# A change to a kernel

A Trainium2 kernel in raw Bass. Each change is traced through the code before it is run; then its result is given, and at the end why.

## The inputs

From the reference program:

~~~python
kernel_name = 'mk_decoder_preln_d2_seqx_r4_db0a2b'
~~~

The reference program's inputs, by name, type and shape:

~~~text
x: float32 [16, 112, 256]
ctx_1024: float32 [16, 375, 256]
mask_Bx1xSxS2_if1: int32 [16, 1, 112, 375]
mask_Bx1xSxS2_bk0: bool [16, 1, 112, 375]
L0_attn_qkv_w: float32 [3072, 256]
L0_attn_z_w: float32 [1024, 256]
L0_attn_b_w: float32 [8, 256]
L0_attn_a_w: float32 [8, 256]
L0_attn_conv_w: float32 [3072, 1, 4]
L0_attn_dt_bias: float32 [8]
L0_attn_A_log: float32 [8]
L0_attn_norm_w: float32 [128]
L0_attn_out_w: float32 [256, 1024]
L0_xattn_Wv: float32 [256, 256]
L0_xattn_Wk: float32 [256, 256]
L0_xattn_Wq: float32 [256, 256]
L0_xattn_Wo: float32 [256, 256]
L0_xattn_bo: float32 [256]
L0_ffn_gate_w: float32 [8, 256]
L0_ffn_gate_b: float32 [8]
L0_ffn_expert_w: float32 [8, 256, 256]
L0_ffn_expert_b: float32 [8, 256]
L1_attn_Wq: float32 [256, 256]
L1_attn_Wk: float32 [256, 256]
L1_attn_Wv: float32 [256, 256]
L1_xattn_Wq: float32 [256, 256]
L1_xattn_bq: float32 [256]
L1_xattn_Wk: float32 [256, 256]
L1_xattn_bk: float32 [256]
L1_xattn_Wv: float32 [256, 256]
L1_xattn_bv: float32 [256]
L1_xattn_Wo: float32 [256, 256]
L1_xattn_bo: float32 [256]
L1_ffn_w1_w: float32 [1024, 256]
L1_ffn_w1_s: float32 [1024]
L1_ffn_w2_w: float32 [1024, 256]
L1_ffn_w2_s: float32 [1024]
L1_ffn_h1_w: float32 [1024, 1024]
L1_ffn_h1_s: float32 [1024]
L1_ffn_h2_w: float32 [1024, 1024]
L1_ffn_h2_s: float32 [1024]
L1_ffn_w3_w: float32 [256, 1024]
L1_ffn_w3_s: float32 [256]
~~~

## The kernel

This version passes the check below. Parts that the changes do not touch are left out, as marked.

~~~python
from contextlib import ExitStack
import numpy as np
import concourse.bass as bass
from concourse import mybir
F32 = mybir.dt.float32
BF16 = mybir.dt.bfloat16
I32 = mybir.dt.int32
U8 = mybir.dt.uint8
ACT = mybir.ActivationFunctionType
ALU = mybir.AluOpType
AXX = mybir.AxisListType.X
B, T, D = 16, 112, 256
S2 = 375
KD = D // 128
G = 4
GT = G * T
NG = B // G
HEADS, DK = 8, 128
TAPS = 4
XH, XD = 16, 16
CK = 125
NC = S2 // CK
EXPERTS = 8
HID = 1024
HT = HID // 128
QT = HT // 2
# ... lines 27 to 32 stand in the diff
PAIRS = T // PAIR
HALF = BLOCK // 2
NEAR, MID, FAR = PAIR, 2 * PAIR, 3 * PAIR
AHEAD = 8
RINGS = 9
SMALL_DONE = 2 * HALF + 2
UNITS = HEADS * NG
ALL = B * HEADS
LN_GDN, LN_MOE, LN_ATTN, LN_FFN = 0, 4, 8, 12
SIGNALS = """
w_first kq_w0 kq_w1 vz_w0 vz_w1 w_moe w_x1 w_ffn x_in0 x_in1 x_in2 x_in3 c_ident c_ba c_gdn setup_dve setup_act setup_pool out_done hidden_w0 hidden_w1
ln ln_rstd xn lnT lnT_act lnT_dve
ba ba_in soft_plus gates
zeros proj_kq tap_kq conv_kq proj_vz tap_v conv_v cum_ps cum_w cum_in0 cum_in1 logs kk tanh sz gamma gam kq N0 QG vtok W0
# ... lines 47 to 53 stand in the diff
"""
def nth(unit, per, n=0):
    return unit * per + n + 1
class Box:
    pass
def p3(ap):
# ... lines 60 to 64 left out
def heads_of(ap):
    return ap.rearrange("p (h t) -> p h t", h=XH)
def memory(nc, ctx):
    k = Box()
    def sb(name, shape, dt=F32):
        return ctx.enter_context(nc.sbuf_tensor(name, shape, dt))
    k.x = sb("x", [T, B, D])
    k.ident = sb("ident", [128, 128])
# ... lines 73 to 84 left out
    k.gdn_out_w = sb("gdn_out_w", [128, HEADS, D])
    k.xw = [{n: sb(f"x{n}{l}", [128, KD, D]) for n in ("q", "k", "v", "o")} for l in range(2)]
    k.xb_row = [sb(f"xo_bias{l}", [128, D]) for l in range(2)]
    k.xb_col = sb("xb_col", [128, 3, KD])
    k.q_keep = sb("q_keep", [128, 4])
    k.k_keep = sb("k_keep", [128, 4])
    k.k_bias = sb("k_bias", [128, 4])
# ... lines 92 to 98 stand in the diff
    k.expert_b = sb("expert_b", [EXPERTS, D])
    k.attn_w = sb("attn_w", [128, KD, 3 * D])
    k.w12 = sb("w12", [128, 2, KD, HID])
    k.hw = [sb(f"h{n}_w", [128, HT, HID]) for n in (1, 2)]
    k.w3 = sb("w3", [128, HT, D])
    k.hid_s = sb("hid_s", [128, 4, HT])
    k.w3_s = sb("w3_s", [T, D])
# ... lines 106 to 109 left out
    k.xn = sb("xn", [T, G, D])
    k.xT = sb("xT", [128, KD, GT])
    k.big_a = sb("big_a", [128, HT, GT])
    k.big_b = sb("big_b", [128, HT, GT])
    k.silu = sb("silu", [128, 2, GT])
    k.small = sb("small", [T, 16, G * EXPERTS])
    k.soft = sb("soft", [128, G, T])
    mixed = sb("mixed", [128, GT])
    k.soft_max = sb("soft_max", [T, 4, G])
    k.ps = ctx.enter_context(nc.psum_tensor("ps", [128, 8, 512], F32))
# ... lines 120 to 124 left out
    k.On = k.xn[:, 0:2, :].rearrange("p a b -> p (a b)")
# ... lines 126 to 175 left out
    k.PTx = [room(NC * T, 0) for _ in range(8)]
    k.even = late[96:128, taken[0] - 8 * NC * T:taken[0]]
    k.mask_W = [room(NC * T, 0, I32, CK) for _ in range(2)]
    k.Kx = [room(2 * KD * S2, 1).rearrange("p (z k t) -> p z k t", z=2, k=KD)]
    k.Vx = [room(NC * XH * 32, 1).rearrange("p (c h d) -> p c h d", c=NC, h=XH) for _ in range(2)]
    k.Kx.append(room(2 * KD * S2, 1).rearrange("p (z k t) -> p z k t", z=2, k=KD))
# ... lines 182 to 190 stand in the diff
    k.PTs = k.big_a[0:T, 4, :]
    def cut(ap, n, words):
        return [ap[:, i * words:(i + 1) * words] for i in range(n)]
    flat_kq = kq_w[:, :, :].rearrange("p a b -> p (a b)")
    silu = k.silu[:, :, :].rearrange("p a b -> p (a b)")
# ... lines 196 to 215 left out
        ins = dve.bn_stats(k.stats[:, j, :], k.x[:, first + j, :])
# ... lines 217 to 219 left out
        ins = dve.bn_aggr(k.mean_var[:, j, :], k.stats[:, j, :])
# ... lines 221 to 226 left out
        ins = dve.tensor_scalar(k.xn[:, j, :], k.x[:, first + j, :], k.mean_var[:, j, 0:1], k.rstd[:, j:j + 1],
                                ALU.subtract, ALU.mult)
# ... lines 229 to 238 left out
        ins = pe.transpose(k.ps[:, bank, j * T:(j + 1) * T], k.xn[:, j, c * 128:(c + 1) * 128], k.ident[0:T, 0:T])
    ins.then_inc(s["lnT"], 1)
def ln_copy(eng, k, s, n, c, bank, dst, done):
    eng.wait_ge(s["lnT"], nth(n, KD, c))
    if done == "lnT_act":
        eng.activation(dst, k.ps[:, bank, 0:GT], ACT.Copy).then_inc(s[done], 1)
    else:
        eng.tensor_copy(dst, k.ps[:, bank, 0:GT]).then_inc(s[done], 1)
# ... lines 247 to 265 left out
        ins = dve.bn_stats(stats[:, q, :], k.x[:, q, :])
# ... lines 267 to 269 left out
        ins = dve.bn_aggr(mean_var[:, q, :], stats[:, q, :])
# ... lines 271 to 281 left out
        ins = dve.tensor_scalar(start_xn(k, g)[:, j, :], k.x[:, q, :], mean_var[:, q, 0:1], rstd[:, q:q + 1],
                                ALU.subtract, ALU.mult)
# ... lines 284 to 291 left out
def start_dve_gate_out(dve, k, s):
# ... lines 293 to 297 left out
    dve.scalar_tensor_tensor(k.gate_rows[:, 1], t2.rearrange("p s h -> p h s"), -1.0,
                             k.decay[:, :].unsqueeze(2).to_broadcast([T, HEADS, B]), ALU.mult, ALU.mult).then_inc(s["gates"], 1)
def start_dve_bias(dve, k, s):
# ... lines 301 to 303 left out
    dve.scalar_tensor_tensor(k.gate_rows[:, 0], bb.rearrange("p s h -> p h s"), -1.0,
                             k.ps[0:T, 6, 0:ALL].rearrange("p (h s) -> p h s", h=HEADS), ALU.mult, ALU.subtract).then_inc(s["gates"], 1)
# ... lines 306 to 310 left out
def start_act_cum(act, k, s):
    act.wait_ge(s["cum_ps"], 1)
    act.activation(k.cum_rows, k.ps[0:ALL, 5, 0:T], ACT.Copy).then_inc(s["setup_act"], 1)
# ... lines 314 to 320 left out
def start_pe_turn(pe, k, s, g):
    pe.wait_ge(s["xn"], g + 1)
    if g >= 2:
        pe.wait_ge(s["lnT_act"], g - 1)
        pe.wait_ge(s["lnT_dve"], g - 1)
# ... lines 326 to 329 left out
def start_pe_gates(pe, k, s, g):
    if g == 0:
        pe.wait_ge(s["c_ba"], 48)
    pe.wait_ge(s["lnT_act"], g + 1)
    pe.wait_ge(s["lnT_dve"], g + 1)
# ... lines 335 to 340 left out
def start_act_copy(act, k, s, g):
    for c, done in enumerate(("lnT_act", "lnT_dve")):
        act.wait_ge(s["lnT"], nth(g, KD, c))
        act.activation(k.gdn_xT[:, g, c, :], k.ps[:, turn_banks(g)[c], 0:GT], ACT.Copy).then_inc(s[done], 1)
def start_act_soft_plus(act, k, s):
# ... lines 346 to 352 left out
    act.activation(t1, t1, ACT.Ln, bias=1.0).then_inc(s["soft_plus"], 1)
    act.wait_ge(s["soft_plus"], 3)
    act.activation(bb, bb, ACT.Ln, bias=1.0).then_inc(s["soft_plus"], 1)
# ... lines 356 to 376 left out
def invert_half_row(dve, k, s, h, t):
# ... lines 378 to 385 left out
    else:
        dve.wait_ge(s["tri"], first)
        tmp = k.tri_tmp[:, 0:2 * t * t].rearrange("p (e c m) -> p e c m", e=2, c=t)
        dve.tensor_tensor(tmp, N[:, :, 0:t, t].unsqueeze(2).to_broadcast([128, 2, t, t]), inverse[:, :, 0:t, 0:t],
                          ALU.mult).then_inc(s["tri"], 1)
        dve.wait_ge(s["tri"], first + 1)
        dve.tensor_reduce(inverse[:, :, 0:t, t], tmp, AXX, ALU.add).then_inc(s["tri"], 1)
def join_halves(dve, k, s, h, part):
    first = SMALL_DONE * h + 2 * HALF - 3 + 2 * part
    N = k.NI[:, 0:BLOCK * BLOCK].rearrange("p (m t) -> p t m", m=BLOCK)
# ... lines 396 to 399 left out
    if part == 0:
        rows, cols, to = inverse[:, 0:HALF, 0:HALF], N[:, HALF:, 0:HALF], between
    else:
        rows, cols, to = between, inverse[:, HALF:, HALF:].rearrange("p n t -> p t n"), inverse[:, 0:HALF, HALF:]
    dve.wait_ge(s["tri"], first)
    dve.tensor_tensor(tmp, rows.unsqueeze(2).to_broadcast(shape), cols.unsqueeze(1).to_broadcast(shape), ALU.mult).then_inc(s["tri"], 1)
# ... lines 406 to 411 left out
def join(eng, k, s, h, part):
# ... lines 413 to 416 left out
    def product(rows, cols):
        eng.tensor_tensor(tmp, halves(rows).unsqueeze(2).to_broadcast([128, HALF, BLOCK, BLOCK]),
                          cols.rearrange("p (a b) -> p a b", a=BLOCK).unsqueeze(1).to_broadcast([128, HALF, BLOCK, BLOCK]),
                          ALU.mult).then_inc(s["pair"], 1)
# ... lines 421 to 437 left out
def gdn_pe(pe, k, s):
    ps = k.ps
# ... lines 440 to 467 left out
    def values(f, slot):
# ... lines 469 to 474 left out
        elif slot == 8:
            if is_late(f - 1):
                pe.wait_ge(s["N0"], UNITS)
                pe.wait_ge(s["sz"], f)
            elif f >= 2:
                pe.wait_ge(s["gdn_x"], f - 1)
# ... lines 481 to 486 left out
    def solve(u, part):
        h, g = u // NG, u % NG
        M, R = k.M[u % 2], k.R[u % 2]
        if part == "M":
            pe.wait_ge(s["N0"], u + 1)
            pe.wait_ge(s[f"dn_in{h % 2}"], 192 * (h // 2 + 1))
            if is_late(u):
                pe.wait_ge(s["QG"], UNITS)
# ... lines 495 to 527 left out
    def out_of(u):
        pe.wait_ge(s["R_sum"], u + 1)
        pe.wait_ge(s["W0"], u + 1)
        if u:
            pe.wait_ge(s["On"], u)
# ... lines 533 to 536 left out
    def tail(u, slot):
        if slot == 2:
            pe.wait_ge(s["On"], u + 1)
            pe.wait_ge(s["sz"], min(u + 2, UNITS))
            if is_late(u):
                pe.wait_ge(s["gdn_x"], u)
# ... lines 543 to 545 left out
        elif slot == 4:
            pe.wait_ge(s["gated"], u + 1)
            if u:
                pe.wait_ge(s["gdn_x"], u)
# ... lines 550 to 611 left out
    for u in range(UNITS - AHEAD, UNITS):
# ... lines 613 to 620 left out
        else:
            pe.wait_ge(s["sz"], UNITS)
# ... lines 623 to 639 left out
def gdn_act(act, k, s):
    ps = k.ps
    def keys(a, slot):
# ... lines 643 to 645 left out
        if slot == 0:
            act.wait_ge(s["proj_kq"], 2 * a + 1)
            act.activation(kT, ps[:, k_bank, 0:GT], ACT.Copy, scale=k.taps[:, h, 1, TAPS - 1:TAPS]).then_inc(s["tap_kq"], 1)
        elif slot == 2:
            act.wait_ge(s["proj_kq"], 2 * a + 2)
            act.activation(qT, ps[:, q_bank, 0:GT], ACT.Copy, scale=k.taps[:, h, 0, TAPS - 1:TAPS]).then_inc(s["tap_kq"], 1)
# ... lines 652 to 656 left out
    def values(f, slot):
        h = f // NG
        if slot == 6:
            act.wait_ge(s["proj_vz"], 2 * f + 1)
            act.activation(k.vT, ps[:, 3, 0:GT], ACT.Copy, scale=k.taps[:, h, 2, TAPS - 1:TAPS]).then_inc(s["tap_v"], 1)
        elif slot == 8:
            act.wait_ge(s["proj_vz"], 2 * f + 2)
            act.activation(k.zT, ps[:, gate_z_bank(f), 0:GT], ACT.Tanh, scale=0.5).then_inc(s["tanh"], 1)
        elif slot == 13:
# ... lines 666 to 668 left out
            act.activation(k.W0[f % 2], ps[0:T, 3, 0:G * DK], ACT.Copy).then_inc(s["W0"], 1)
    def solve(u, part):
        if part == "R":
# ... lines 672 to 674 left out
            act.activation(k.R[u % 2], p3(ps[0:T, 7, 0:GT]), ACT.Copy).then_inc(s["R"], 1)
        elif part == "A":
# ... lines 677 to 679 left out
            act.activation(k.A[0:FAR], four(ps[0:FAR, 5, 0:G * FAR])[:, :, NEAR:], ACT.Copy).then_inc(s["A"], 1)
    def squares(u):
        act.wait_ge(s["O"], u + 1)
        for j in range(G):
            ins = act.activation(k.On[:, j * DK:(j + 1) * DK], ps[0:T, 6, j * DK:(j + 1) * DK], ACT.Square, scale=DK ** -0.5,
                                 accum_out=k.var_eps[:, j:j + 1])
        ins.then_inc(s["squares"], 1)
    def scale_out(u):
# ... lines 688 to 690 left out
        ins.then_inc(s["On"], 1)
# ... lines 692 to 749 left out
def gdn_dve(dve, k, s):
    ps = k.ps
    def other_taps(h, n, bank, dst, tapped, done, at):
        dve.wait_ge(s[tapped[0]], tapped[1])
        for i in range(1, TAPS):
            dve.scalar_tensor_tensor(p3(dst)[:, :, i:], p3(ps[:, bank, 0:GT])[:, :, 0:T - i],
                                     k.taps[:, h, n, TAPS - 1 - i:TAPS - i], p3(dst)[:, :, i:], ALU.mult, ALU.add).then_inc(s[done], 1)
            if i < TAPS - 1:
                dve.wait_ge(s[done], at + i)
    def keys(a, slot):
# ... lines 760 to 766 left out
        elif slot == 4:
# ... lines 768 to 773 left out
            dve.tensor_tensor(p3(k.N0[a % RINGS]), p3(ps[0:T, k_bank, 0:GT]), k.gam[a % 2], ALU.mult).then_inc(s["N0"], 1)
        elif slot == 10:
# ... lines 776 to 779 left out
            dve.tensor_tensor(p3(k.QG[a % RINGS]), p3(ps[0:T, q_bank, 0:GT]), k.gam[a % 2], ALU.mult).then_inc(s["QG"], 1)
    def values(f, slot):
# ... lines 782 to 784 left out
        elif slot == 9:
# ... lines 786 to 788 left out
            dve.scalar_tensor_tensor(k.sz[f % 2], k.zT, 1.0, ps[:, gate_z_bank(f), 0:GT], ALU.add, ALU.mult).then_inc(s["sz"], 1)
    def solve(u, part):
        y_ps = four(ps[0:FAR, 5, 0:G * FAR])
        if part == "M":
# ... lines 793 to 795 left out
            dve.tensor_tensor(k.M[u % 2], four(ps[0:T, matrix_bank(u), 0:G * FAR]),
                              k.off_blocks[:, 0:FAR].unsqueeze(1).to_broadcast([T, G, FAR]), ALU.mult).then_inc(s["M"], 1)
# ... lines 798 to 806 left out
    def tail(u, slot):
        g = u % NG
        if slot == 3:
            dve.wait_ge(s["oT"], u + 1)
            if u == 0:
                dve.wait_ge(s["setup_dve"], 1)
            dve.scalar_tensor_tensor(k.oT, ps[:, 4, 0:GT], k.norm_w[:, 0:1], k.sz[u % 2], ALU.mult, ALU.mult).then_inc(s["gated"], 1)
        elif slot == 5:
# ... lines 815 to 820 left out
            ins.then_inc(s["gdn_x"], 1)
    def rows(h, ts):
# ... lines 823 to 837 left out
    for a in range(1, AHEAD + 1):
# ... lines 839 to 855 left out
        if a == 2:
            dve.tensor_scalar(k.norm_w[:, :], k.norm_w[:, :], -0.5, None, ALU.mult).then_inc(s["setup_dve"], 1)
# ... lines 858 to 913 left out
    for slot in (3, 5):
        if slot == 5:
            dve.memset(k.even, EVEN).then_inc(s["setup_dve"], 1)
            mask_weights(dve, k, s, 0, 0)
        tail(UNITS - 1, slot)
def gdn_pool(pool, k, s):
    def logs(a):
# ... lines 921 to 925 left out
        pool.tensor_tensor(cum, cum, k.gate_rows[:, 0, h, G * g:G * g + G].unsqueeze(2).to_broadcast([T, G, T]), ALU.add).then_inc(s["logs"], 1)
        pool.wait_ge(s["logs"], 2 * a + 1)
        pool.tensor_scalar(cum, cum, 0.0, None, ALU.min).then_inc(s["logs"], 1)
    def gammas(a):
# ... lines 930 to 932 left out
        pool.tensor_tensor(k.gam[a % 2], p3(k.gamma), k.minus_upto[:, :].unsqueeze(1).to_broadcast([T, G, T]), ALU.mult).then_inc(s["gam"], 1)
    def root(u):
        pool.wait_ge(s["squares"], u + 1)
# ... lines 936 to 970 left out
def gdn_sp(sp, k, s, a):
    def cumulative(unit):
# ... lines 973 to 977 left out
        sp.dma_start(k.cum[unit % 2], k.cum_d[h, G * g:G * g + G].unsqueeze(0).to_broadcast([T, G, T])).then_inc(s[f"cum_in{unit % 2}"], 16)
# ... lines 979 to 1033 left out
    def weights(name, h):
# ... lines 1035 to 1039 left out
    for u in range(-AHEAD, UNITS):
# ... lines 1041 to 1058 left out
        if is_unit(f) and f % NG == 0 and 1 <= f // NG < HEADS - 1:
            sp.wait_ge(s["proj_vz"], 2 * f)
            weights("vz", f // NG + 1)
# ... lines 1062 to 1070 left out
QUADS = 4
RING = 8
POOL_BANKS = 6
LN_NEXT = (LN_MOE, LN_FFN)
def is_sequence(c):
    return 0 <= c < B
def quad_at(step):
    return step // QUADS, step % QUADS
def score_bank(Q, r):
# ... lines 1080 to 1085 stand in the diff
    n = l * B + seq
    sp.dma_start(k.ctx[n % 2][:, :, 0:S2], a["ctxT"][seq]).then_inc(s[f"ctx{n % 2}"], 16)
    if n >= 2:
        sp.wait_ge(s["mask"], n - 1)
    sp.dma_start(k.mask_raw[l][n % 2], a[f"mask{l}"][seq]).then_inc(s[f"mask_in{n % 2}"], 16)
    if n >= 2:
        sp.wait_ge(s["mask_W"], n - 1)
    sp.dma_start(k.maskT_raw[l][n % 2], a[f"maskT{l}"][seq]).then_inc(s[f"mask_in{n % 2}"], 16)
def cross_sp(sp, k, s, a, l):
    base = l * B
    if l == 0:
        sp.wait_ge(s["proj_kq"], 2 * UNITS)
        sp.wait_ge(s["proj_vz"], 2 * UNITS)
        cross_in_sp(sp, k, s, a, 0, 0)
        sp.wait_ge(s["O"], UNITS)
# ... lines 1101 to 1103 left out
    for seq in range(2 if l == 0 else 0, B):
        sp.wait_ge(s["v_proj"], base + seq - 1)
        cross_in_sp(sp, k, s, a, l, seq)
def cross_head_pe(pe, k, s, l, part):
    ps, w, n = k.ps, k.xw[l], l * B
# ... lines 1109 to 1134 left out
def cross_head_act(act, k, s, l, part):
# ... lines 1136 to 1145 left out
    elif part == 2:
        act.activation(k.Vx[n % 2][0:CK + 1, 2, :, 0:XD], heads_of(k.ps[0:CK + 1, HEAD_V, KD * T:KD * T + D]), ACT.Copy).then_inc(s["V"], 1)
# ... lines 1148 to 1151 left out
def cross_norm_act(act, k, s, l, seq, bank):
    n = l * B + seq
    act.wait_ge(s["xnT"], n + 1)
    act.activation(k.xT[:, :, 0:T], k.ps[:, bank, 0:KD * T].rearrange("p (k t) -> p k t", k=KD), ACT.Copy).then_inc(s["xT"], 1)
def cross_keys_act(act, k, s, l, seq, m, bank):
    n = l * B + seq
    act.wait_ge(s["k_proj"], 2 * n + m + 1)
    if n >= 2:
        act.wait_ge(s["ST"], XH * (n - 1))
    for z in range(2):
        bias = k.k_bias[:, 2 * m + z:2 * m + z + 1] if l else k.k_keep[:, 2 + z:3 + z]
        act.activation(k.Kx[n % 2][:, z, m, :], k.ps[:, bank, 0:S2], ACT.Identity, scale=k.k_keep[:, z:z + 1],
                       bias=bias).then_inc(s["k_sb"], 1)
def cross_queries_act(act, k, s, l, seq, bank):
    n = l * B + seq
    act.wait_ge(s["q_proj"], n + 1)
    if n >= 2:
        act.wait_ge(s["S"], XH * (n - 1))
        act.wait_ge(s["qx"], QUADS * (n - 1))
    for z in range(2):
# ... lines 1172 to 1175 left out
        else:
            for m in range(KD):
                ins = act.activation(k.Qz[n % 2][:, z, m, :], k.ps[:, bank, m * T:(m + 1) * T], ACT.Identity, scale=keep,
                                     bias=k.q_bias[:, 2 * m + z:2 * m + z + 1])
    ins.then_inc(s["qz"], 1)
def cross_head_dve(dve, k, s, l, part):
    if part == 0 and l == 0:
        dve.wait_ge(s["w_first"], W_FIRST)
        dve.wait_ge(s["gdn_x"], UNITS - NG + 1)
        cross_norm_dve(dve, k, s, 0, 0, 0)
        dve.wait_ge(s["R_ps"], UNITS)
        dve.wait_ge(s["proj_vz"], 2 * UNITS)
        dve.memset(k.neg_max, 0.0)
        for p in range(2):
            dve.memset(k.Vx[p][96:, :, :, XD:], float(S2)).then_inc(s["setup_dve"], 1)
            dve.wait_ge(s["setup_dve"], 2 + p)
            ins = dve.memset(k.Vx[p][0:CK, :, :, XD:], 1.0)
        ins.then_inc(s["setup_dve"], 1)
        dve.wait_ge(s["setup_dve"], 4)
# ... lines 1195 to 1210 left out
def mask_weights(dve, k, s, l, seq):
    n = l * B + seq
    dve.wait_ge(s[f"mask_in{n % 2}"], 32 * (n // 2 + 1))
    if n >= 2:
        dve.wait_ge(s["weights"], 3 * QUADS * (n - 1))
        dve.wait_ge(s["weights0"], QUADS * (n - 1))
# ... lines 1217 to 1220 left out
def cross_norm_dve(dve, k, s, l, seq, part):
# ... lines 1222 to 1230 left out
    else:
# ... lines 1232 to 1234 left out
        dve.tensor_scalar(k.c_xn, k.x[:, seq, :], k.mean_var[:, 0, 0:1], k.c_rstd[:, :], ALU.subtract, ALU.mult).then_inc(s["c_xn"], 1)
# ... lines 1236 to 1239 left out
def cross_pe(pe, k, s, l):
    ps, w, base = k.ps, k.xw[l], l * B
    last = QUADS * (base + B) - 1
    def scores(seq, q):
        n, m, z = base + seq, q // 2, q % 2
        Q = 4 * n + q
        if q == 0:
            pe.wait_ge(s["k_sb"], 4 * n + 2)
            pe.wait_ge(s["qz"], n + 1)
            if n == B:
                pe.wait_ge(s["V"], 2 * n + 1)
        elif q == 1:
            pe.wait_ge(s["V"], 2 * n + 1)
            if n == B:
                pe.wait_ge(s["attn_x"], 2 * NG)
        elif q == 2:
            pe.wait_ge(s["k_sb"], 4 * n + 4)
        if seq == 0 and q == 1:
            pe.wait_ge(s["k_sb"], 4 * n + 4)
        for r in range(4):
            if Q == 0 and r == 1:
                pe.wait_ge(s["k_sb"], 4)
            if r < 2 and Q:
                pe.wait_ge(s["max"], 4 * Q - 1 + r)
            elif r >= 2 and Q >= 2:
                pe.wait_ge(s["exp"], 4 * Q - 9 + r)
            rows = slice(32 * r, 32 * r + 32)
            pe.matmul(ps[0:T, score_bank(Q, r), 0:S2], k.Qz[n % 2][rows, z, m, :], k.Kx[n % 2][rows, z, m, :],
                      start=True, stop=True).then_inc(s["S"], 1)
    def maxima(seq, q):
        Q = 4 * (base + seq) + q
        pe.wait_ge(s["max"], 4 * Q + 4)
        if Q:
            pe.wait_ge(s["exp"], 4 * Q - 1)
        pe.transpose(ps[:, turned_bank(Q, 0), NC * T:(NC + 1) * T], k.neg_max[:, q % 2, :], k.ident[0:T, 0:T]).then_inc(s["max_T"], 1)
    def turned(seq, q):
# ... lines 1276 to 1278 left out
        if Q:
            pe.wait_ge(s["exp"], 4 * Q)
        if Q < last:
            pe.wait_ge(s["max"], 4 * Q + 6)
        for c in range(NC):
            for r in range(4):
                rows = slice(32 * r, 32 * r + 32)
                ins = pe.matmul(ps[0:CK, turned_bank(Q, r), c * T:(c + 1) * T], k.Kx[n % 2][rows, z, m, c * CK:(c + 1) * CK],
                                k.Qx[Q % 2][rows, :], start=True, stop=True)
                if c == NC - 1:
                    ins.then_inc(s["ST"], 1)
    def apply(seq, q):
        n = base + seq
        Q = 4 * n + q
        pe.wait_ge(s["weights0"], Q + 1)
        pe.wait_ge(s["weights"], 3 * (Q + 1))
# ... lines 1295 to 1319 stand in the diff
        ins.then_inc(s["k_proj"], 1)
    def norm_turn(seq):
        n = base + seq
        pe.wait_ge(s["V"], 2 * n)
        pe.wait_ge(s["c_xn"], n + 1)
        for c in range(KD):
            ins = pe.transpose(ps[:, 7, c * T:(c + 1) * T], k.c_xn[:, c * 128:(c + 1) * 128], k.ident[0:T, 0:T])
        ins.then_inc(s["xnT"], 1)
    def values(n, c, at):
        rows = CK + c // 2
        for i in range(KD):
            ins = pe.matmul(ps[0:rows, 7, at:at + D], k.ctx[n % 2][:, i, c * CK:c * CK + rows],
                            w["v"][:, i, :], start=(i == 0), stop=(i == KD - 1))
        return ins
    def queries(seq):
        n = base + seq
# ... lines 1336 to 1342 left out
    def values_01(seq):
        n = base + seq
        if seq:
            pe.wait_ge(s["k_sb"], 4 * n + 4)
            if seq >= 2:
                pe.wait_ge(s["c_x"], n - 1)
            values(n, 0, 0)
        values(n, 1, D).then_inc(s["v_proj"], 1)
    def values_first():
        if l == 0:
            pe.wait_ge(s["gdn_x"], UNITS)
# ... lines 1354 to 1391 stand in the diff
        n = base + seq
        if q == 0 and is_sequence(seq):
            keys(seq, 1)
        elif q == 1 and is_sequence(seq):
            values_01(seq)
        elif q == 2 and is_sequence(seq + 1):
            queries(seq + 1)
        elif q == 3 and is_sequence(seq + 1):
            keys(seq + 1, 0)
        elif (seq, q) == (B - 1, 2):
# ... lines 1402 to 1408 stand in the diff
            gating_pe(pe, k, s, 0, 4)
    def late(seq, q):
        n = base + seq
        if q == 0 and is_sequence(seq - 2):
# ... lines 1413 to 1424 stand in the diff
        ago, a_q = quad_at(step - 2)
        if step == 1:
            values_first()
        if is_sequence(seq):
            scores(seq, q)
        if is_sequence(before):
            maxima(before, b_q)
        if step:
            early(seq, q)
        if is_sequence(before):
            turned(before, b_q)
        if (seq, q) == (B, 1):
            pe.wait_ge(s["exp"], (l + 1) * B * XH)
            if l == 0:
                expert_pe(pe, k, s, 0, 0)
            else:
                pe.wait_ge(s["w_ffn"], 64)
                pe.wait_ge(s["lnT_dve"], LN_FFN + KD)
# ... lines 1443 to 1463 left out
def cross_act(act, k, s, l):
    ps, base = k.ps, l * B
    def weights(seq, q, r):
        Q = 4 * (base + seq) + q
        act.wait_ge(s["ST"], 4 * Q + r + 1)
        if Q == 0 and r == 0:
            act.wait_ge(s["setup_dve"], 5)
        if Q >= 2:
            act.wait_ge(s["PV"], Q - 1)
        act.activation(k.PTx[(4 * Q + r) % RING][0:CK], ps[0:CK, turned_bank(Q, r), 0:NC * T], ACT.Exp).then_inc(s["exp"], 1)
    def queries(seq):
        n = base + seq
        cross_queries_act(act, k, s, l, seq, 7)
        if n >= 2:
            act.wait_ge(s["PV"], 4 * (n - 1))
        act.activation(k.Vx[n % 2][0:CK + 1, 2, :, 0:XD], heads_of(ps[0:CK + 1, 7, KD * T:KD * T + D]), ACT.Copy).then_inc(s["V"], 1)
    def values_01(seq):
        n = base + seq
        act.wait_ge(s["v_proj"], n + 1)
        act.activation(k.Vx[n % 2][0:CK, 0:2, :, 0:XD], ps[0:CK, 7, :].rearrange("p (c h d) -> p c h d", c=2, h=XH),
                       ACT.Copy).then_inc(s["V"], 1)
    def middle(seq, q):
# ... lines 1486 to 1503 stand in the diff
        n = base + seq
        if q == 0 and seq and is_sequence(seq):
            cross_keys_act(act, k, s, l, seq, 1, 7)
        elif q == 1 and is_sequence(seq):
            values_01(seq)
        elif l and (seq, q) == (B, 1):
# ... lines 1510 to 1520 stand in the diff
                gating_act(act, k, s, 0, 3)
            elif l == 0 and seq == B:
                gating_act(act, k, s, 0, 11)
            elif l and seq == B:
                ffn_act_gate(act, k, s, 0, 1)
        elif q == 3 and is_sequence(seq + 1):
            cross_keys_act(act, k, s, l, seq + 1, 0, 7)
        if is_sequence(before):
            for r in range(3):
                weights(before, b_q, r)
        middle(seq, q)
        if is_sequence(before):
            weights(before, b_q, 3)
        if l == 0 and (seq, q) == (B, 0):
            gating_act(act, k, s, 0, 9)
def cross_dve(dve, k, s, l):
    ps, base = k.ps, l * B
    def maximum(seq, q, r):
# ... lines 1539 to 1547 left out
        at = 32 * r + (XD if q % 2 == 0 else 0)
        dve.tensor_tensor_reduce(k.masked[r % 2], ps[0:T, score_bank(Q, r), 0:S2], k.mask_add[n % 2], -1.0, 3.0e38, ALU.add, ALU.min,
                                 k.neg_max[:, q % 2, at:at + 1]).then_inc(s["max"], 1)
    def less_maximum(seq, q):
        n, m, z = base + seq, q // 2, q % 2
# ... lines 1553 to 1556 left out
        dve.tensor_tensor(k.Qx[Q % 2], k.Qz[n % 2][:, z, m, :], ps[:, turned_bank(Q, 0), NC * T:(NC + 1) * T], ALU.add).then_inc(s["qx"], 1)
    def weights(seq, q):
        n = base + seq
        Q = 4 * n + q
        if q == 0:
            dve.wait_ge(s["mask_W"], n + 1)
# ... lines 1563 to 1578 stand in the diff
        dve.wait_ge(s["x_bias"], n + 1)
        dve.tensor_tensor(k.x[:, seq, :], k.x[:, seq, :], ps[0:T, 7, 0:D], ALU.add).then_inc(s["c_x"], 1)
    for step in range((B + 1) * QUADS + 1):
        seq, q = quad_at(step)
        before, b_q = quad_at(step - 1)
# ... lines 1584 to 1602 stand in the diff
            cross_norm_dve(dve, k, s, l, seq + 1, 1)
        if is_sequence(seq):
            maximum(seq, q, 3)
        if step == 0:
            cross_norm_dve(dve, k, s, l, 1, 0)
        if q == 1 and is_sequence(seq + 1):
            context_sum(dve, k, s, base + seq + 1)
        elif q == 2 and is_sequence(seq + 1):
# ... lines 1611 to 1645 left out
def cross_pool(pool, k, s, l):
    base = l * B
    def weights(seq, q, r):
# ... lines 1649 to 1652 left out
        pool.wait_ge(s["exp"], 4 * Q + r + 1)
        P = k.PTx[(4 * Q + r) % RING][0:CK]
        pool.tensor_tensor(P.bitcast(I32), P.bitcast(I32), k.mask_W[n % 2], ALU.mult).then_inc(s["weights"], 1)
    def mask(seq):
        n = base + seq
        pool.wait_ge(s[f"mask_in{n % 2}"], 32 * (n // 2 + 1))
        if n >= 2:
            pool.wait_ge(s["max"], XH * (n - 1))
        pool.tensor_scalar(k.mask_add[n % 2], k.mask_raw[l][n % 2], 0.0, NEG, ALU.is_equal, ALU.mult).then_inc(s["mask"], 1)
    def add_bias(seq):
        pool.wait_ge(s["c_xn"], base + seq + 1)
        pool.tensor_tensor(k.x[:, seq, :], k.x[:, seq, :], k.xb_row[l][0:T, :], ALU.add).then_inc(s["x_bias"], 1)
    mask(0)
    add_bias(0)
    for step in range((B + 1) * QUADS + 1):
        seq, q = quad_at(step)
        before, b_q = quad_at(step - 1)
# ... lines 1670 to 1689 left out
def gating_pe(pe, k, s, g, piece):
    ps, xT = k.ps, k.moe_xT[g % 2]
    if piece == 3:
        ln_pe(pe, k, s, LN_MOE + g, 6)
    elif piece == 4:
        pe.wait_ge(s["lnT_act"], LN_MOE + g + 1)
        pe.wait_ge(s["lnT_dve"], LN_MOE + g + 1)
# ... lines 1697 to 1710 left out
    elif piece == 12:
# ... lines 1712 to 1715 left out
        ins.then_inc(s["bias"], 1)
def expert_pe(pe, k, s, g, n):
    ps, j, e, bank = k.ps, n // 4, 2 * (n % 4), n % 4
# ... lines 1719 to 1721 left out
        ins = pe.matmul(ps[0:T, bank, :], k.moe_xT[g % 2][:, c, j * T:(j + 1) * T], k.expert_w[:, c, e * D:(e + 2) * D],
                        start=(c == 0), stop=(c == KD - 1))
    ins.then_inc(s["expert"], 1)
BEGUN = 4
def experts_pe(pe, k, s):
    pe.wait_ge(s["c_x"], B)
# ... lines 1728 to 1737 left out
def gating_act(act, k, s, g, piece):
# ... lines 1739 to 1746 left out
    elif piece == 11:
        act.wait_ge(s["gateT_ps"], g + 1)
        if g:
            act.wait_ge(s["bias"], g)
        act.activation(k.gateT, k.ps[0:EXPERTS, 5, 0:GT], ACT.Copy).then_inc(s["gateT"], 1)
def experts_act(act, k, s):
# ... lines 1753 to 1756 left out
    act.activation(k.attn_w[:, :, 0:D], two(k.ps[:, 5, :]), ACT.Copy).then_inc(s["fold"], 1)
    ln_copy(act, k, s, LN_ATTN, 0, 6, attn_xT(k, 0)[:, 0, :], "lnT_act")
def gating_dve(dve, k, s, g, piece):
    ps = k.ps
# ... lines 1761 to 1803 left out
    elif piece == 13:
        dve.wait_ge(s["bias"], g + 1)
# ... lines 1806 to 1809 left out
def expert_dve(dve, k, s, g, n):
    ps, j, e, bank = k.ps, n // 4, 2 * (n % 4), n % 4
# ... lines 1812 to 1814 left out
    for q in range(2):
        if 32 * g + 2 * n + q:
            dve.wait_ge(s["moe_x"], 32 * g + 2 * n + q)
        dve.scalar_tensor_tensor(xs, ps[0:T, bank, q * D:(q + 1) * D], small_tile(k, GATES[g % 2])[:, j, e + q:e + q + 1], xs,
                                 ALU.mult, ALU.add).then_inc(s["moe_x"], 1)
# ... lines 1820 to 1848 left out
def attention_pe(pe, k, s):
    ps, q_sb = k.ps, k.big_b
    def project_q(g):
        pe.wait_ge(s["lnT_act"], LN_ATTN + g + 1)
        pe.wait_ge(s["lnT_dve"], LN_ATTN + g + 1)
# ... lines 1854 to 1906 left out
def attention_act(act, k, s):
    ps, q_sb = k.ps, k.big_b
    def queries(g):
        for n in range(KD):
            act.wait_ge(s["qk"], nth(g, KD, n))
            act.activation(q_sb[:, n, :], ps[:, Q_BANKS[n], 0:GT], ACT.Copy, scale=1.0 / 16).then_inc(s["q_sb"], 1)
# ... lines 1913 to 1921 left out
    for g in range(NG):
# ... lines 1923 to 1934 left out
        act.activation(k.PTs, ps[0:T, 1, 0:GT], ACT.Copy).then_inc(s["A_PT"], 1)
# ... lines 1936 to 1939 left out
def attention_dve(dve, k, s):
    ps = k.ps
# ... lines 1942 to 1944 left out
    for g in range(NG):
# ... lines 1946 to 1951 left out
        dve.tensor_tensor(k.soft[0:T, :, :], p3(ps[0:T, 0, 0:GT]),
                          k.causal_neg[:, :].unsqueeze(1).to_broadcast([T, G, T]), ALU.add).then_inc(s["A_soft"], 1)
# ... lines 1954 to 1961 left out
        dve.reciprocal(tot, tot).then_inc(s["A_soft"], 1)
# ... lines 1963 to 1984 left out
def ffn_sp(sp, k, s, a, out):
    sp.wait_ge(s["PV"], 2 * B * QUADS)
# ... lines 1987 to 2002 left out
def ffn_act_gate(act, k, s, g, m):
# ... lines 2004 to 2006 left out
    act.activation(k.silu[:, m % 2, :], k.ps[:, 2 + m % 2, 0:GT], ACT.Silu, scale=k.hid_s[:, 0, m:m + 1]).then_inc(s["silu"], 1)
def ffn_dve_gate(dve, k, s, g, m):
    dve.wait_ge(s["silu"], nth(g, HT, m))
    dve.wait_ge(s["w12"], nth(g, 2 * HT, 2 * m + 1))
    dve.scalar_tensor_tensor(k.big_a[:, m, :], k.ps[:, 4 + m % 2, 0:GT], k.hid_s[:, 1, m:m + 1], k.silu[:, m % 2, :],
                             ALU.mult, ALU.mult).then_inc(s["h0"], 1)
# ... lines 2013 to 2034 left out
def weight_sums(eng, k, s, n, part):
# ... lines 2036 to 2039 left out
    if part == 3 and n == 0:
        eng.wait_ge(s["o_proj"], 2 * B)
# ... lines 2042 to 2070 left out
def ffn_pe(pe, k, s):
    ps = k.ps
# ... lines 2073 to 2085 left out
    def weights(q, p):
# ... lines 2087 to 2113 left out
    def layer_by_halves(q):
# ... lines 2115 to 2123 left out
        if n and g < NG - 1:
            if g == 0:
                pe.wait_ge(s["c_x"], 2 * B)
# ... lines 2127 to 2155 left out
    for g in range(NG):
        if g:
            pe.wait_ge(s["lnT_dve"], LN_FFN + KD * g + KD)
# ... lines 2159 to 2165 left out
        if g < NG - 1:
            pe.wait_ge(s["lnT_dve"], LN_FFN + KD * (g + 2))
# ... lines 2168 to 2173 left out
def ffn_act(act, k, s):
    ps = k.ps
    def gelu(dst, m, source, columns, scale):
        act.activation(dst[:, m, columns], source, ACT.Gelu, scale=scale[:, m:m + 1]).then_inc(s["gelu"], 1)
    def layer_by_halves(q):
        n = q % 2
        dst, scale = (k.big_b, k.big_a)[n], k.hid_s[:, 2 + n, :]
        def copy(m):
            act.wait_ge(s["h12"], product_done(q, 1, m))
            act.activation(first_product(k, q, m), ps[:, product_bank(1, m), FIRST_HALF], ACT.Copy).then_inc(s["gelu"], 1)
# ... lines 2184 to 2207 left out
def ffn_dve(dve, k, s):
    ps = k.ps
# ... lines 2210 to 2244 left out
    for g in range(NG):
# ... lines 2246 to 2274 left out
        for n, j in enumerate(RESULTS):
            dve.wait_ge(s["y_ps"], G * g + n + 1)
            dve.tensor_tensor(y[:, j, :], ps[0:T, 4 + j, 0:D], k.w3_s[:, :], ALU.mult).then_inc(s["y"], 1)
# ... lines 2278 to 2286 left out
def sync_program(sp, k, s, a, out):
# ... lines 2288 to 2291 left out
    sp.dma_start(k.ident[:, :], a["ident"]).then_inc(s["c_ident"], 16)
# ... lines 2293 to 2307 left out
    def cross_weights(l):
        for n in "qkvo":
            sp.dma_start(k.xw[l][n][:, :, :], a[f"x{l}_W{n}"]).then_inc(s[("w_first", "w_x1")[l]], 16)
# ... lines 2311 to 2316 left out
    sp.dma_start(k.xb_col[:, :, :], a["x1_bqkv"]).then_inc(s["w_x1"], 16)
# ... lines 2318 to 2364 left out
def lay_out(i):
    def c(v):
        return np.ascontiguousarray(v)
    def rows_of(w):
        return c(w.reshape(-1, 128, w.shape[-1]).transpose(1, 0, 2))
    def wide(v, n):
        return c(np.broadcast_to(v, (n, v.shape[-1])))
    def cols_of(v):
        return c(v.reshape(-1, 128).T)
# ... lines 2374 to 2381 left out
    a["ident"] = np.eye(128, dtype=f)
    a["upto"] = (t[:, None] <= t[None, :]).astype(f)
    a["off_blocks"] = (t[:, None] // PAIR > t[None, :] // PAIR).astype(f)
    a["block_eye"] = wide(np.eye(BLOCK, dtype=f).reshape(BLOCK * BLOCK), 128)
    a["minus_upto"] = np.where(t[:, None] <= t[None, :], f(-1), f(0))
    a["causal_neg"] = np.where(t[None, :] > t[:, None], f(NEG), f(0))
    a["rank"] = wide(np.tile(EXPERTS - np.arange(EXPERTS), G).astype(f), T)
    qkvz = np.concatenate([i["L0_attn_qkv_w"], i["L0_attn_z_w"]], 0)
# ... lines 2390 to 2392 left out
    a["ba_w"] = rows_of(c(np.concatenate([i["L0_attn_b_w"], i["L0_attn_a_w"]], 0).T))
    a["dt_bias"] = wide(i["L0_attn_dt_bias"], T)
    a["A_log"] = wide(i["L0_attn_A_log"], T)
    a["norm_w"] = c(i["L0_attn_norm_w"].reshape(128, 1))
    a["gdn_out_w"] = rows_of(c(i["L0_attn_out_w"].T))
# ... lines 2398 to 2410 stand in the diff
    a["expert_b"] = i["L0_ffn_expert_b"]
    a["attn_w"] = rows_of(np.concatenate([i["L1_attn_Wq"].T, i["L1_attn_Wk"].T, i["L1_attn_Wv"]], 1))
    a["w12"] = c(np.stack([rows_of(c(i["L1_ffn_w1_w"].T)), rows_of(c(i["L1_ffn_w2_w"].T))], 1))
    a["h1"] = rows_of(c(i["L1_ffn_h1_w"].T))
    a["h2"] = rows_of(c(i["L1_ffn_h2_w"].T))
    a["w3"] = rows_of(c(i["L1_ffn_w3_w"].T))
    a["hid_s"] = c(np.stack([cols_of(i[f"L1_ffn_{n}_s"]) for n in ("w1", "w2", "h1", "h2")], 1))
    a["w3_s"] = wide(i["L1_ffn_w3_s"], T)
    return {n: c(v) for n, v in a.items()}
def build(nc, shapes):
    a = {n: nc.dram_tensor(f"in_{n}", s, mybir.dt.from_np(d), kind="ExternalInput").ap() for n, (s, d) in shapes.items()}
    out = nc.dram_tensor("out", (NG, G, T, D), F32, kind="ExternalOutput").ap()
    decoder(nc, a, out)
def kernel(**inputs):
    import concourse.bacc as bacc
    from concourse.bass_utils import run_bass_kernel_spmd
    arrays = lay_out({n: np.asarray(v) for n, v in inputs.items()})
# ... lines 2428 to 2432 left out
~~~

## The check

Each version is built for the chip and then run in the instruction-level simulator with its race detector on. The run must end, and the outputs must be finite and agree with the reference within bounds. A version can fail by a data race, a semaphore race, a deadlock, NaN or inf, wrong values, a read of memory that it has not written, or a refusal by the build. The simulator fills memory that was never written with NaN and refuses most reads of bytes that still belong to an earlier tile.

## Change 1, to the kernel above

~~~diff
--- before.py
+++ after.py
@@ -27,6 +27,7 @@
 NT = GT // 2
 NEG = -1.0e30
 EVEN = 1.0e-30
+SQUARE = 32
 W_FIRST = 16 * 11
 BLOCK = 14
 PAIR = 2 * BLOCK
@@ -47,7 +48,7 @@
 nd_w0 nd_w1 ni_in c_in tri td_w pair_in pair off_w dn_in0 dn_in1 M_ps M R_ps R Y1 A Y2 less Y3 R_sum O squares o_var o_rstd On oT gated out gdn_x
 ctx0 ctx1 ctx_sum mask_in0 mask_in1 k_bias
 c_ln c_rstd c_xn k_proj k_sb xnT xT q_proj qz v_proj V mask mask_W S max max_T qx ST
-exp weights0 weights PV oa c_oT inv on x_bias onT_ps onT o_proj c_x
+exp weights0 weights PV o_tok inv on x_bias on_raw onT o_proj c_x
 logits route ex gateT_ps gateT bias bias_x expert moe_x
 fold qk q_sb v_ps v_sb A_S A_soft A_P A_PT_ps A_PT A_PV attn_x
 w12 silu h0 h12 combined mixed gelu y_ps y ffn_x
@@ -92,7 +93,7 @@
     k.q_bias = sb("q_bias", [128, 4])
     k.c_var = sb("c_var", [T, 1])
     k.c_rstd = sb("c_rstd", [T, 1])
-    k.inv = sb("inv", [T, XH])[:, :]
+    k.inv = sb("inv", [128, XH])[:, :]
     k.gate_w = sb("gate_w", [128, KD, EXPERTS])
     k.gate_b = sb("gate_b", [T, EXPERTS])
     k.expert_w = sb("expert_w", [128, KD, EXPERTS * D])
@@ -182,9 +183,9 @@
     k.ctx = [t.rearrange("p (k t) -> p k t", k=KD) for t in (kq_w[:, :, :].rearrange("p a b -> p (a b)")[:, 0:KD * (S2 + 1)],
                                                              room(KD * (S2 + 1), 1))]
     k.c_xn = k.xn[:, 2, :]
-    k.oa = k.big_b[:, 0, :]
-    k.on = k.big_b[0:T, 1, 0:D]
-    k.onT = k.big_b[:, 2, 0:KD * T]
+    turned = k.big_b[:, 0:2, :].rearrange("p a b -> p (a b)")
+    k.o_tok, k.on = turned[:, 0:XH * SQUARE], turned[:, XH * SQUARE:XH * SQUARE + XH * XD]
+    k.onT, k.on_raw = k.big_b[:, 2, 0:KD * 4 * SQUARE], k.big_b[:, 3, 0:KD * 4 * SQUARE]
     k.gateT = k.big_a[0:EXPERTS, 0, :]
     k.moe_xT = [k.big_a[:, 5:7, :], k.big_a[:, 1:3, :]]
     k.v_attn = k.big_a[0:T, 0:3, :].rearrange("p a b -> p (a b)")[:, 0:G * D].rearrange("p (g d) -> p g d", g=G)
@@ -1080,6 +1081,8 @@
     return (8 * Q + r) % POOL_BANKS
 def turned_bank(Q, r):
     return (8 * Q + 12 + r) % POOL_BANKS
+def squares(ap, n):
+    return ap.rearrange("p (n b t) -> p b n t", n=n, t=SQUARE)
 HEAD_K, HEAD_Q, HEAD_V = 2, 3, 5
 HEAD_K2 = (1, 7)
 def cross_in_sp(sp, k, s, a, l, seq):
@@ -1295,25 +1298,23 @@
         if q == 0:
             pe.wait_ge(s["V"], 2 * (n + 1))
             if n:
-                pe.wait_ge(s["oa"], n)
+                pe.wait_ge(s["o_tok"], n)
+            else:
+                pe.wait_ge(s["setup_dve"], 6)
         for c in range(NC):
             rows = CK + c // 2
             for r in range(4):
-                ins = pe.matmul(ps[32 * r:32 * r + 32, 6, q * T:(q + 1) * T], k.Vx[n % 2][0:rows, c, 4 * q + r, :],
+                ins = pe.matmul(ps[32 * r:32 * r + 32, 6, q * 128:q * 128 + T], k.Vx[n % 2][0:rows, c, 4 * q + r, :],
                                 k.PTx[(4 * Q + r) % RING][0:rows, c * T:(c + 1) * T], start=(c == 0), stop=(c == NC - 1))
         ins.then_inc(s["PV"], 1)
     def keys(seq, m):
         n = base + seq
         if m and seq:
             pe.wait_ge(s["k_sb"], 4 * n + 2)
-            if seq >= 2:
-                pe.wait_ge(s["onT"], n - 1)
         elif not m:
             pe.wait_ge(s[f"ctx{n % 2}"], 16 * (n // 2 + 1))
             pe.wait_ge(s["qz"], n + 1)
             pe.wait_ge(s["V"], 2 * n + 1)
-            if seq >= 2:
-                pe.wait_ge(s["on"], n - 1)
         for c in range(KD):
             ins = pe.matmul(ps[:, 7, 0:S2], w["k"][:, c, m * 128:(m + 1) * 128], k.ctx[n % 2][:, c, 0:S2],
                             start=(c == 0), stop=(c == KD - 1))
@@ -1354,38 +1355,17 @@
         else:
             pe.wait_ge(s["k_sb"], 4 * B + 4)
         values(base, 0, 0)
-    def output_turn(seq):
-        n = base + seq
-        pe.wait_ge(s["oa"], n + 1)
-        if is_sequence(seq + 2):
-            pe.wait_ge(s["qz"], n + 3)
-            pe.wait_ge(s["V"], 2 * n + 5)
-        elif is_sequence(seq + 1):
-            pe.wait_ge(s["V"], 2 * n + 4)
-            if l == 0:
-                pe.wait_ge(s["lnT_act"], LN_MOE + 1)
-            else:
-                pe.wait_ge(s["lnT_dve"], LN_FFN + 1)
-        else:
-            pe.wait_ge(s["c_x"], n)
-        for i in range(QUADS):
-            ins = pe.transpose(ps[0:T, 7, i * 128:(i + 1) * 128], k.oa[:, i * T:(i + 1) * T], k.ident[:, :])
-        ins.then_inc(s["c_oT"], 1)
-    def output_back(seq):
-        n = base + seq
-        pe.wait_ge(s["on"], n + 1)
-        if seq == B - 2:
-            pe.wait_ge(s["lnT_dve"], (LN_MOE + 1, LN_FFN + KD)[l])
-        for c in range(KD):
-            ins = pe.transpose(ps[:, 7, c * T:(c + 1) * T], k.on[:, c * 128:(c + 1) * 128], k.ident[0:T, 0:T])
-        ins.then_inc(s["onT_ps"], 1)
     def output(seq):
         n = base + seq
         pe.wait_ge(s["onT"], n + 1)
         if is_sequence(seq + 2):
             pe.wait_ge(s["k_sb"], 4 * n + 12)
+        elif is_sequence(seq + 1):
+            pe.wait_ge(s["lnT_dve"], (LN_MOE + 1, LN_FFN + KD)[l])
+        else:
+            pe.wait_ge(s["c_x"], n)
         for c in range(KD):
-            ins = pe.matmul(ps[0:T, 7, 0:D], k.onT[:, c * T:(c + 1) * T], w["o"][:, c, :],
+            ins = pe.matmul(ps[0:T, 7, 0:D], k.onT[:, c * 128:c * 128 + T], w["o"][:, c, :],
                             start=(c == 0), stop=(c == KD - 1))
         ins.then_inc(s["o_proj"], 1)
     def early(seq, q):
@@ -1402,7 +1382,10 @@
             pe.wait_ge(s["V"], 2 * (n + 1))
             ln_pe_half(pe, k, s, LN_NEXT[l], 0, 7)
         elif (seq, q) == (B - 1, 3):
-            pe.wait_ge(s["on"], n)
+            if l == 0:
+                pe.wait_ge(s["lnT_act"], LN_MOE + 1)
+            else:
+                pe.wait_ge(s["lnT_dve"], LN_FFN + 1)
             ln_pe_half(pe, k, s, LN_NEXT[l], 1, 7)
         elif l == 0 and (seq, q) == (B, 0):
             pe.wait_ge(s["w_moe"], 64)
@@ -1413,12 +1396,6 @@
             output(seq - 2)
         elif q == 1 and is_sequence(seq + 1):
             norm_turn(seq + 1)
-        elif q == 2 and is_sequence(seq - 1):
-            output_turn(seq - 1)
-        elif q == 3 and is_sequence(seq - 1):
-            if is_sequence(seq + 1):
-                pe.wait_ge(s["k_sb"], 4 * n + 6)
-            output_back(seq - 1)
     for step in range((B + 1) * QUADS + 1):
         seq, q = quad_at(step)
         before, b_q = quad_at(step - 1)
@@ -1486,18 +1463,12 @@
         n = base + seq
         if q == 1 and is_sequence(seq + 1):
             cross_norm_act(act, k, s, l, seq + 1, 7)
-        elif q == 3:
-            if is_sequence(seq - 1):
-                act.wait_ge(s["onT_ps"], n)
-                if n >= 2:
-                    act.wait_ge(s["o_proj"], n - 1)
-                if l == 0:
-                    ins = act.activation(k.onT, ps[:, 7, 0:KD * T], ACT.Copy)
-                else:
-                    for c in range(KD):
-                        ins = act.activation(k.onT[:, c * T:(c + 1) * T], ps[:, 7, c * T:(c + 1) * T], ACT.Identity,
-                                             bias=k.xb_col[:, 2, c:c + 1])
-                ins.then_inc(s["onT"], 1)
+        elif l and q == 3 and is_sequence(seq - 1):
+            act.wait_ge(s["on_raw"], seq)
+            act.wait_ge(s["o_proj"], n - 1)
+            for c in range(KD):
+                ins = act.activation(k.onT[:, c * 128:c * 128 + T], k.on_raw[:, c * 128:c * 128 + T], ACT.Identity, bias=k.xb_col[:, 2, c:c + 1])
+            ins.then_inc(s["onT"], 1)
     for step in range((B + 1) * QUADS + 1):
         seq, q = quad_at(step)
         before, b_q = quad_at(step - 1)
@@ -1510,11 +1481,6 @@
             act.wait_ge(s["w_ffn"], 64)
             ffn_act_gate(act, k, s, 0, 0)
         elif q == 2:
-            if is_sequence(seq - 1):
-                act.wait_ge(s["PV"], 4 * n)
-                if n >= 2:
-                    act.wait_ge(s["c_oT"], n - 1)
-                act.activation(k.oa, ps[:, 6, 0:GT], ACT.Copy).then_inc(s["oa"], 1)
             if is_sequence(seq + 1):
                 queries(seq + 1)
             elif l == 0 and seq == B - 1:
@@ -1563,16 +1529,28 @@
         dve.wait_ge(s["exp"], 4 * Q + 4)
         P = k.PTx[(4 * Q + 3) % RING][0:CK]
         dve.tensor_tensor(P, P, k.mask_W[n % 2], ALU.min).then_inc(s["weights0"], 1)
+    def tokens(seq):
+        n = base + seq
+        dve.wait_ge(s["PV"], 4 * (n + 1))
+        dve.transpose(k.o_tok, squares(ps[:, 6, :], QUADS)).then_inc(s["o_tok"], 1)
     def normalize(seq):
         n = base + seq
-        o_ps = heads_of(ps[0:T, 7, :])
-        dve.wait_ge(s["c_oT"], n + 1)
-        dve.reciprocal(k.inv, o_ps[:, :, XD]).then_inc(s["inv"], 1)
+        o_tok = k.o_tok.rearrange("p (h c) -> p h c", h=XH)
+        dve.wait_ge(s["o_tok"], n + 1)
+        dve.reciprocal(k.inv, o_tok[:, :, XD]).then_inc(s["inv"], 1)
         dve.wait_ge(s["inv"], n + 1)
-        if n:
-            dve.wait_ge(s["onT_ps"], n)
-        dve.tensor_tensor(heads_of(k.on), o_ps[:, :, 0:XD], k.inv.unsqueeze(2).to_broadcast([T, XH, XD]),
-                          ALU.mult).then_inc(s["on"], 1)
+        dve.tensor_tensor(heads_of(k.on), o_tok[:, :, 0:XD], k.inv.unsqueeze(2).to_broadcast([128, XH, XD]), ALU.mult).then_inc(s["on"], 1)
+    def channels(seq):
+        n = base + seq
+        dve.wait_ge(s["on"], n + 1)
+        if l == 0:
+            if seq:
+                dve.wait_ge(s["o_proj"], n)
+            dve.transpose(squares(k.onT, KD), k.on).then_inc(s["onT"], 1)
+        else:
+            if seq:
+                dve.wait_ge(s["onT"], n)
+            dve.transpose(squares(k.on_raw, KD), k.on).then_inc(s["on_raw"], 1)
     def add_output(seq):
         n = base + seq
         dve.wait_ge(s["o_proj"], n + 1)
@@ -1584,19 +1562,27 @@
         ago, a_q = quad_at(step - 2)
         if q == 1 and is_sequence(seq - 2) and seq < B:
             add_output(seq - 2)
-        if q == 3 and is_sequence(seq - 1):
-            normalize(seq - 1)
+        if step == 0 and l == 0:
+            dve.wait_ge(s["On"], UNITS)
+            dve.wait_ge(s["gdn_x"], UNITS)
+            dve.memset(ps[:, 6, :].rearrange("p (q t) -> p q t", q=QUADS)[:, :, T:], 0.0).then_inc(s["setup_dve"], 1)
         if is_sequence(before):
             less_maximum(before, b_q)
         if is_sequence(seq):
             maximum(seq, q, 0)
             maximum(seq, q, 1)
+        if q == 2 and is_sequence(seq - 1):
+            tokens(seq - 1)
+        if q == 3 and is_sequence(seq - 1):
+            channels(seq - 1)
         if is_sequence(ago):
             weights(ago, a_q)
         if l and (seq, q) in ((B - 1, 2), (B - 1, 3)):
             ln_copy(dve, k, s, LN_FFN, q - 2, 7, k.xT[:, q - 2, :], "lnT_dve")
         if is_sequence(seq):
             maximum(seq, q, 2)
+        if q == 2 and is_sequence(seq - 1):
+            normalize(seq - 1)
         if q == 0 and seq and is_sequence(seq + 1):
             cross_norm_dve(dve, k, s, l, seq + 1, 0)
         if q == 1 and is_sequence(seq + 1):
@@ -2398,13 +2384,13 @@
     quads = np.arange(D).reshape(KD, 4, 2, XD).transpose(0, 2, 1, 3).reshape(D)
     for n in "qkvo":
         for l, w in enumerate((i[f"L0_xattn_W{n}"].T, i[f"L1_xattn_W{n}"])):
-            a[f"x{l}_W{n}"] = rows_of(c(w[:, quads] if n == "v" else w[quads] if n == "o" else w))
+            a[f"x{l}_W{n}"] = rows_of(c(w[:, quads] if n == "v" else w))
     a["x0_bo"] = wide(i["L0_xattn_bo"], 128)
     a["x1_bo"] = wide(i["L1_xattn_bo"], 128)
     other = (np.arange(128) // XD) % 2
     a["q_keep"] = np.stack([other == 0, other == 1] * 2, 1).astype(f) * np.array([1 / 16, 1 / 16, 1 / 4, 1 / 4], f)
     a["k_keep"] = np.stack([other == 0, other == 1, np.arange(128) % 32 == XD, np.arange(128) % 32 == 0], 1).astype(f)
-    a["x1_bqkv"] = c(np.stack([cols_of(i["L1_xattn_bq"]), cols_of(i["L1_xattn_bk"]), cols_of(i["L1_xattn_bv"][quads])], 1))
+    a["x1_bqkv"] = c(np.stack([cols_of(i["L1_xattn_bq"]), cols_of(i["L1_xattn_bk"]), cols_of(i["L1_xattn_bv"])], 1))
     a["gate_w"] = rows_of(c(i["L0_ffn_gate_w"].T))
     a["gate_b"] = wide(i["L0_ffn_gate_b"], T)
     a["expert_w"] = rows_of(c(i["L0_ffn_expert_w"].transpose(1, 0, 2).reshape(D, EXPERTS * D)))
~~~

### Trace

1. Hunks in order.
- `SQUARE = 32`. Semaphores `oa`, `c_oT`, `onT_ps` become `o_tok`, `on_raw`.
- `k.inv` grows from 112 to 128 partitions.
- `k.o_tok`, `k.on` take `big_b[:, 0:2]`; `k.onT` is `big_b[:, 2]`; `k.on_raw` is `big_b[:, 3]`.
- `squares` gives a block view.
- `apply` writes bank 6 at stride 128 and adds the waits `o_tok`, `setup_dve` 6.
- `keys` drops its waits on `onT` and `on`. `output_turn` and `output_back` go. `output` and the LN half get new waits.
- ACT loses the `oa` copy. For l=1 it only adds the bias.
- DVE gains `tokens`, a new `normalize`, `channels` and a memset of bank 6 padding.
- The host drops the `quads` order for Wo and bv.

2. Sizes. `big_b[:, 0:2]` has 2*448 = 896 words. `o_tok` takes 512 and `on` 256, to 768. `onT` and `on_raw` take 2*4*32 = 256 of 448. `apply` reaches column 3*128+112 = 496 of 512. All fit. Whether hidden views use `big_b[:, 3]` is in lines left out.

3. Head order. `squares(ps[:, 6, :], 4)` walks blocks as (b, n), with b the token block and n the quad. The Trainium skill's VectorE page says the DVE transposes independent 32x32 blocks. So partition 32r+t', block (b, n), column c holds channel c of slot 4n+r for token 32b+t'. `on` packs 16 columns per block. Its 32-column block 2b+n//2 holds channels 16(n%2)+d. The second transpose puts them at `onT` partition 32r+16(n%2)+d, tile n//2, token 32b+t'. V slot 4(2k+m)+r holds original head 8k+2r+m under `quads`. The landing position is 128k+32r+16m+d, which is that head in natural order. Unpermuted Wo and bv are right.

4. Is bank 6 protected between sequences? `apply` at q=0 waits `o_tok` n. `tokens(n)` waits `PV` 4(n+1). For n=16, `o_tok` 16 means sequence 15 was read. Sequence 0 waits `setup_dve` 6: norm_w gives 1, the Vx memsets 2, 3, 4, `k.even` 5, the new memset 6. ACT's wait for 5 is still met by `k.even`. The memset itself waits `On` and `gdn_x` at UNITS, after the last ACT read of bank 6. The count agrees.

5. Removed waits in `keys`. They kept bank 7 from being overwritten under `normalize` and the ACT `onT` copy. Neither now touches bank 7. At (seq,3), `keys(seq+1, 0)` still waits `qz` n+1 and `V` 2n+1, so the previous contents are drained. `output(seq-2)` at (seq,0) waits `k_sb` 4(seq-2)+12 = 4*seq+4, the copies of `keys(seq, 1)`. `values_01` then waits `c_x`. For seq=14 of l=0, `output` waits `lnT_dve` LN_MOE+1; for 15 it waits `c_x` 15. The (B-1,3) half waits for the copy of half 0. Bank 7 closes.

6. DVE dependences. `tokens(n)` at (n+1,2), `normalize` later in that step with a wait on `o_tok` n+1, a wait on `inv` n+1 before the multiply, and `channels(n)` at (n+1,3) with a wait on `on` n+1. Each read-after-write has its semaphore. `channels` for l=0 waits `o_proj` n before rewriting `onT`; output n-1 is issued at (n+1,0), before it.

7. l=1. `on_raw` counts from 1 because only l=1 increments it. ACT at (seq,3) waits `on_raw` seq, which `channels(seq-1)` has brought to seq. `o_proj` n-1 covers the earlier reader of `onT`. DVE waits `onT` n before rewriting `on_raw`. At seq=1 ACT waits `on_raw` 1 and `o_proj` 16, both reachable. At seq=16 the waits are 16 and 31; output 30 is issued at (16,0). No cycle shows.

8. Transpose operand: PSUM read, 4-byte dtype, SBUF output, one tensor input, so the PSUM rules hold. The input is `[128, 4, 4, 32]` while the output is `[128, 512]`. Whether the builder accepts differing ranks, or fp32, the Trainium skill does not say. This stays a small open risk.

9. What lies in the padding? PE writes columns q*128 to q*128+111. Columns 112 to 127 of each quad are read by the full-bank transpose. Unwritten PSUM would be NaN, or old GDN output; the memset sets `ps[:, 6, ...][:, :, T:]` to `0.0`. So the read is of written bytes.

10. Follow those zeros. Token 112+i is block b=3, t'=16+i. For sequence 0, `o_tok` at partitions 32r+16 to 32r+31, h = 12 to 15, is 0 in all 32 columns, XD included. `normalize` then runs `dve.reciprocal(k.inv, o_tok[:, :, XD])` on all 128 partitions and all 16 blocks. On 64 partitions, four entries of `k.inv` are 1/0 = inf.

11. Does a line clamp this? Between `reciprocal` and `tensor_tensor` there is only `dve.wait_ge(s["inv"], n + 1)`. The product is 0 * inf = NaN in `k.on`, columns 192 to 255, of the same 64 partitions. `channels` moves these NaNs into `onT` columns 112 to 127 of each tile.

12. Do they reach the output? `output` takes `k.onT[:, c * 128:c * 128 + T]`, columns 0 to 111 of each tile. Padding tokens are excluded, and the l=1 bias copy also takes T columns. The final output stays finite. The inf and NaN are therefore on the way only, written by instructions from the first `normalize` onward, on every schedule. The check names a NaN or inf as a failure mode; whether intermediates count is the remaining doubt.

13. For l=1 the padding holds what later phases left in bank 6. No printed line resets it, and values are arbitrary, possibly finite. The l=0 occurrence is met first anyway.

14. Weighing. Layout, semaphore counts and bank 7 ordering close by the lines above. The builder's view of the transpose shapes is a lesser unknown. The certain event is `reciprocal` on the zeroed padding in sequence 0, giving inf and then NaN in `k.on`. The forecast is a stop for NaN or inf on the way; should only outputs be examined, the slice to T would let the version pass.

Verdict before the run: it produces NaN or inf (chance of passing: 30 in 100).

### Result

The version produced NaN or inf.

~~~text
NonfiniteError: inv has 4096 nonfinite elements, 12.5%
~~~

## Trying a fix

Steps 9 to 11 found this fault. The 4096 `inv` elements are the broadcast operand of `tensor_tensor`: 64 partitions, 4 entries, 16 channels, 12.5% of 32768. A repair can supply nonzero padding; the memset value does so at the source, without another instruction or count.

~~~diff
--- before.py
+++ after.py
@@ -1566,5 +1566,5 @@
             dve.wait_ge(s["On"], UNITS)
             dve.wait_ge(s["gdn_x"], UNITS)
-            dve.memset(ps[:, 6, :].rearrange("p (q t) -> p q t", q=QUADS)[:, :, T:], 0.0).then_inc(s["setup_dve"], 1)
+            dve.memset(ps[:, 6, :].rearrange("p (q t) -> p q t", q=QUADS)[:, :, T:], 1.0).then_inc(s["setup_dve"], 1)
         if is_sequence(before):
             less_maximum(before, b_q)
~~~

With 1.0 in columns 112 to 127 of each quad, the padding gives reciprocal 1 and product 1, both finite, and `apply` never overwrites it during l=0. Real tokens, counts and space stay as they were. The remaining risk is l=1, where left-out phases may leave an exact zero in bank 6 padding, or reuse of bank 6 after `tokens(15)`. Passing is likely. Chance of passing: 85 in 100.

The patched version passed the check.

The run confirms that nonzero padding suffices in the simulator; the patched version was not run on a chip. The patch cures the fault at its source and gives up no overlap or part of the change. It resets nothing for l=1, whose padding rests on left-out lines. Nonzero padding in bank 6 is not the only possible repair. A clamp of the `XD` column to a small positive value before `dve.reciprocal` should keep the denominators nonzero in both layers, for one more instruction and one more wait per sequence. That is not run.

## Why change 1 failed

The rule comes from the message: a nonfinite intermediate fails once a VectorE instruction such as this `tensor_tensor` reads it as float32, even where no result depends on it. Previously, `normalize` read `ps[0:T, 7, :]` and `k.inv` had T partitions, so only real denominators were inverted. By the printed code a chip's output would not be harmed; only the checker objects. That is not run.

The trace in hindsight. Steps 10 and 11 decided it, and both hold. The result settles the doubt of step 12, since a nonfinite intermediate that `tensor_tensor` reads counts. The open point of step 8, the transpose's differing shapes and fp32, closes because the patched version passes with the same call. Step 4's placing of `k.even` as increment 5 rested partly on left-out lines. Step 13's missing layer-1 reset remains in the patched version, where the check met no nonfinite value.

To carry over. When a change widens an operation from the real rows to full 32x32 blocks, follow the padding's fill value through each later reciprocal or division; a zero that is safe to read need not be safe as a denominator.
